# Reworked FFN weight-quantisation stream: buffers, rounding arithmetic, store queue, and overlap with the first FFN block

A Trainium2 kernel in raw Bass for eight cores, reviewed for correctness before it was run.

## The reference

~~~python
import numpy as np
import jax
import jax.numpy as jnp
def _softmax(x, axis=-1):
    return jax.nn.softmax(x, axis=axis)
def _gelu(x):
    return jax.nn.gelu(x, approximate=True)
def _silu(x):
    return jax.nn.silu(x)
def _sigmoid(x):
    return jax.nn.sigmoid(x)
def _layernorm(x, axis=-1, eps=1e-5):
    m = jnp.mean(x, axis=axis, keepdims=True)
    v = jnp.var(x, axis=axis, keepdims=True)
    return (x - m) / jnp.sqrt(v + eps)
def _scatter_add(tgt, idx, src, axis=0):
    return tgt.at[idx].add(src)
def _segment_sum(src, seg, n):
    return jax.ops.segment_sum(src, seg, n)
kernel_name = 'mk_seq_postln_d1_jaxref_1024_44a54b'
def setup_inputs(seed: int = 0):
    np.random.seed(seed)
    _w = jnp.asarray
    def _L0_attn_setup():
        import jax, jax.numpy as jnp
        import numpy as np
        import math
        B, T, D = (4, 2048, 1024)
        H = 16
        HD = D // H
        LAT = 128
        ROPE = 32
        EPS = 1e-06
        def rms_norm(x, g):
            rms = jnp.sqrt(jnp.mean(x * x, axis=-1, keepdims=True) + EPS)
            return g * (x / rms)
        key = jax.random.key(seed)
        ks = jax.random.split(key, 7)
        s = lambda fan_in: 1.0 / math.sqrt(fan_in)
        x = jax.random.normal(ks[0], (B, T, D), dtype=jnp.float32)
        Wq = jax.random.normal(ks[1], (D, D), dtype=jnp.float32) * s(D)
        Wkv = jax.random.normal(ks[2], (D, LAT), dtype=jnp.float32) * s(D)
        Wk = jax.random.normal(ks[3], (LAT, H * ROPE), dtype=jnp.float32) * s(LAT)
        Wv = jax.random.normal(ks[4], (LAT, H * (HD - ROPE)), dtype=jnp.float32) * s(LAT)
        Wo = jax.random.normal(ks[5], (D, D), dtype=jnp.float32) * s(D)
        q_g = jnp.ones((HD,), dtype=jnp.float32)
        k_g = jnp.ones((ROPE,), dtype=jnp.float32)
        return {'x': x, 'Wq': Wq, 'Wkv': Wkv, 'Wk': Wk, 'Wv': Wv, 'Wo': Wo, 'q_g': q_g, 'k_g': k_g}
    _L0_attn_in = _L0_attn_setup()
    def _L0_ffn_setup():
        import jax, jax.numpy as jnp
        import numpy as np
        HIDDEN = 1024
        INNER = 4096
        def _weight_quant(w):
            scale = 1.0 / jnp.clip(jnp.mean(jnp.abs(w)), 1e-05)
            wq = jnp.clip(jnp.round(w * scale), -1.0, 1.0) / scale
            return w + jax.lax.stop_gradient(wq - w)
        def _act_quant(x):
            scale = 127.0 / jnp.clip(jnp.max(jnp.abs(x), axis=-1, keepdims=True), 1e-05)
            xq = jnp.clip(jnp.round(x * scale), -128.0, 127.0) / scale
            return x + jax.lax.stop_gradient(xq - x)
        def _bitlinear(x, w):
            return jnp.einsum('bsi,oi->bso', _act_quant(x), _weight_quant(w))
        key = jax.random.key(seed)
        k0, k1, k2, k3 = jax.random.split(key, 4)
        x = jax.random.normal(k0, (4, 2048, HIDDEN), dtype=jnp.float32)
        w_gate = jax.random.normal(k1, (INNER, HIDDEN), dtype=jnp.float32) / np.sqrt(HIDDEN)
        w_up = jax.random.normal(k2, (INNER, HIDDEN), dtype=jnp.float32) / np.sqrt(HIDDEN)
        w_down = jax.random.normal(k3, (HIDDEN, INNER), dtype=jnp.float32) / np.sqrt(INNER)
        return {'x': x, 'w_gate': w_gate, 'w_up': w_up, 'w_down': w_down}
    _L0_ffn_in = _L0_ffn_setup()
    _d = {
        "L0_attn_x": _L0_attn_in["x"],
        "L0_attn_Wq": _L0_attn_in["Wq"],
        "L0_attn_Wkv": _L0_attn_in["Wkv"],
        "L0_attn_Wk": _L0_attn_in["Wk"],
        "L0_attn_Wv": _L0_attn_in["Wv"],
        "L0_attn_Wo": _L0_attn_in["Wo"],
        "L0_attn_q_g": _L0_attn_in["q_g"],
        "L0_attn_k_g": _L0_attn_in["k_g"],
        "L0_ffn_w_gate": _L0_ffn_in["w_gate"],
        "L0_ffn_w_up": _L0_ffn_in["w_up"],
        "L0_ffn_w_down": _L0_ffn_in["w_down"],
    }
    _x0 = _d["L0_attn_x"]
    _d["L0_attn_x"] = jax.random.normal(jax.random.fold_in(jax.random.key(seed), 1), (4, 4096, 1024), dtype=_x0.dtype)
    del _x0
    return _d
def reference(L0_attn_x, L0_attn_Wq, L0_attn_Wkv, L0_attn_Wk, L0_attn_Wv, L0_attn_Wo, L0_attn_q_g, L0_attn_k_g, L0_ffn_w_gate, L0_ffn_w_up, L0_ffn_w_down):
    def _L0_attn_ref(x, Wq, Wkv, Wk, Wv, Wo, q_g, k_g):
        import jax, jax.numpy as jnp
        import numpy as np
        import math
        B, T, D = (4, 2048, 1024)
        H = 16
        HD = D // H
        LAT = 128
        ROPE = 32
        EPS = 1e-06
        def rms_norm(x, g):
            rms = jnp.sqrt(jnp.mean(x * x, axis=-1, keepdims=True) + EPS)
            return g * (x / rms)
        b, t, d = x.shape
        q = (x @ Wq).reshape(b, t, H, HD).transpose(0, 2, 1, 3)
        q = rms_norm(q, q_g)
        kv = x @ Wkv
        k = (kv @ Wk).reshape(b, t, H, ROPE).transpose(0, 2, 1, 3)
        k = rms_norm(k, k_g)
        v_c = (kv @ Wv).reshape(b, t, H, HD - ROPE).transpose(0, 2, 1, 3)
        scores = jnp.einsum('bhtr,bhsr->bhts', q[..., :ROPE], k) / math.sqrt(HD)
        causal = jnp.triu(jnp.ones((t, t), dtype=bool), k=1)
        scores = jnp.where(causal, -jnp.inf, scores)
        probs = jax.nn.softmax(scores, axis=-1)
        out_c = jnp.einsum('bhts,bhsd->bhtd', probs, v_c)
        out = jnp.pad(out_c, ((0, 0), (0, 0), (0, 0), (0, ROPE)))
        out = out.transpose(0, 2, 1, 3).reshape(b, t, d)
        return out @ Wo
    def _L0_ffn_ref(x, w_gate, w_up, w_down):
        import jax, jax.numpy as jnp
        import numpy as np
        HIDDEN = 1024
        INNER = 4096
        def _weight_quant(w):
            scale = 1.0 / jnp.clip(jnp.mean(jnp.abs(w)), 1e-05)
            wq = jnp.clip(jnp.round(w * scale), -1.0, 1.0) / scale
            return w + jax.lax.stop_gradient(wq - w)
        def _act_quant(x):
            scale = 127.0 / jnp.clip(jnp.max(jnp.abs(x), axis=-1, keepdims=True), 1e-05)
            xq = jnp.clip(jnp.round(x * scale), -128.0, 127.0) / scale
            return x + jax.lax.stop_gradient(xq - x)
        def _bitlinear(x, w):
            return jnp.einsum('bsi,oi->bso', _act_quant(x), _weight_quant(w))
        gate = jax.nn.silu(_bitlinear(x, w_gate))
        up = _bitlinear(x, w_up)
        return _bitlinear(gate * up, w_down)
    x = L0_attn_x
    x = _layernorm(x + _L0_attn_ref(x, L0_attn_Wq, L0_attn_Wkv, L0_attn_Wk, L0_attn_Wv, L0_attn_Wo, L0_attn_q_g, L0_attn_k_g), axis=-1)
    x = _layernorm(x + _L0_ffn_ref(x, L0_ffn_w_gate, L0_ffn_w_up, L0_ffn_w_down), axis=-1)
    return x
~~~

## The kernel before

This version passed the check below.

Parts that the change does not touch are left out, as marked.

~~~python
import numpy as np
import concourse.bass as bass
import concourse.mybir as mybir
from contextlib import ExitStack
from concourse.bass_utils import run_bass_kernel_spmd
F32 = mybir.dt.float32
BF16 = mybir.dt.bfloat16
FP8 = mybir.dt.float8e4
AF = mybir.ActivationFunctionType
ALU = mybir.AluOpType
AX = mybir.AxisListType.X
MAGIC = float(np.float32(1.5 * 2 ** 23))
T = 4096
D = 1024
OWN = 2048
INNER = 4096
class Ctr:
    __slots__ = ("h", "v")
    def __init__(self, h):
        self.h = h
        self.v = 0
class Prog:
    ENGS = ("tensor", "vector", "scalar", "gpsimd", "sync")
# ... lines 24 to 26 left out
    def op(self, eng, fn, after=(), inc=None, n=1):
        need = {}
        for tok in after:
            if tok is None:
                continue
            c, v = tok
            if v > self.past[eng].get(id(c), 0) and v > need.get(id(c), (c, 0))[1]:
                need[id(c)] = (c, v)
        for k, (c, v) in need.items():
            self.past[eng][k] = v
        mark = None
        if inc is not None:
            inc.v += n
            mark = (inc, inc.v)
        self.q[eng].append((fn, [(c.h, v) for c, v in need.values()],
                            None if inc is None else (inc.h, n)))
        return mark
    def replay(self, blk):
        def runner(ops):
# ... lines 46 to 59 left out
class Ring:
    def __init__(self, bufs):
        self.bufs = list(bufs)
        self.free = [None] * len(self.bufs)
# ... lines 64 to 77 left out
    def give(self, k, tok):
        self.held[k] = False
        self.free[k] = tok
def build_nc():
    nc = bass.Bass("TRN2", target_bir_lowering=False)
    dx = nc.dram_tensor("xt", [8, 128, 4096], F32, kind="ExternalInput").ap()
    dxo = nc.dram_tensor("xo", [OWN, D], F32, kind="ExternalInput").ap()
    dwq = nc.dram_tensor("wq", [128, 8192], F32, kind="ExternalInput").ap()
    dwkv = nc.dram_tensor("wkv", [128, 1024], F32, kind="ExternalInput").ap()
    dwk = nc.dram_tensor("wk", [128, 512], F32, kind="ExternalInput").ap()
    dwv = nc.dram_tensor("wv", [128, 512], F32, kind="ExternalInput").ap()
    dwo = nc.dram_tensor("woef", [128, 4096], F32, kind="ExternalInput").ap()
    dwf = nc.dram_tensor("wffn", [24, 128, 4096], F32, kind="ExternalInput").ap()
    dgc = nc.dram_tensor("gcol", [128, 2], F32, kind="ExternalInput").ap()
    dgr = nc.dram_tensor("grow", [128, 64], F32, kind="ExternalInput").ap()
    dhf = nc.dram_tensor("hflag", [128, 1], F32, kind="ExternalInput").ap()
    dy = nc.dram_tensor("y", [OWN, D], F32, kind="ExternalOutput").ap()
    sW = nc.dram_tensor("scr_w", [24, 128, 1024], F32, kind="Internal").ap()
    sx1 = nc.dram_tensor("scr_x1", [OWN, D], F32, kind="Internal").ap()
    sxq = nc.dram_tensor("scr_xq", [OWN, D], BF16, kind="Internal").ap()
    P = Prog()
    es = ExitStack()
    with es:
        sem = lambda n: Ctr(es.enter_context(nc.semaphore(n)))
        cT, cA, cV, cG = sem("cT"), sem("cA"), sem("cV"), sem("cG")
        def pe(fn, after=(), sig=False):
            return P.op("tensor", fn, after, cT if sig else None)
        def act(fn, after=()):
            return P.op("scalar", fn, after, cA)
        def dve(fn, after=()):
            return P.op("vector", fn, after, cV)
        def pool(fn, after=()):
            return P.op("gpsimd", fn, after, cG)
        def dma(eng, out, in_, s, after=()):
            return P.op(eng, lambda e: e.dma_start(out=out, in_=in_), after, s, 16)
        def xpose(out, in_, s, after=()):
            return P.op("sync", lambda e: e.dma_start_transpose(out=out, in_=in_), after, s, 16)
        sb = lambda name, shape, dt: es.enter_context(nc.sbuf_tensor(name, shape, dt))
        psb = lambda name, shape, dt: es.enter_context(nc.psum_tensor(name, shape, dt))
        tri = sb("tri", [128, 128], BF16)
        bd32 = sb("bd32", [128, 128], BF16)
        ones32 = sb("ones32", [128, 32], BF16)
        onesf = sb("onesf", [128, 128], F32)
        mhalf = sb("mhalf", [128, 1], F32)
        epsc = sb("epsc", [128, 1], F32)
        gcol = sb("gcol_sb", [128, 2], F32)
        grow = sb("grow_sb", [128, 64], F32)
        hflag = sb("hflag_sb", [128, 1], F32)
        gq = sb("gq", [128, 1], F32)
        negM = sb("negM", [128, 1], F32)
        wabs = sb("wabs", [128, 48], F32)
        wsum = sb("wsum", [128, 3], F32)
        swb = sb("swb", [128, 3], F32)
        wthr = sb("wthr", [128, 6], F32)
        swgu = sb("swgu", [128, 1], F32)
        xsA = sb("xsA", [128, 16], F32)
        xsT = sb("xsT", [128, 16], F32)
        xsC = sb("xsC", [128, 16], F32)
        st6 = sb("st6", [128, 2 * 12], F32)
        mv = sb("mv", [128, 2 * 4], F32)
        sm = sb("sm", [128, 4], F32)
        am = sb("am", [128, 2 * 16], F32)
        fs = sb("fs", [128, 2 * 16], F32)
# ... lines 141 to 145 left out
        R = sb("R", [128, 17408], F32)
        S = sb("S", [128, 8192], F32)
        rv = lambda a, n: R[:, a:a + n]
        h0 = [rv(0, 4096), rv(4096, 4096)]
        hE = rv(8192, 2048).bitcast(BF16)
        NW = 4
        wbuf4 = [rv(10240 + 1024 * k, 1024) for k in range(NW)]
        wbuf = [w.bitcast(FP8) for w in wbuf4]
        hm = [rv(14336 + 512 * k, 512) for k in range(2)]
        hq = [rv(15360 + 512 * k, 512).bitcast(BF16) for k in range(2)]
        tg = [rv(16384 + 512 * k, 512) for k in range(2)]
        NF, KEEP = 6, 2
        fw = [rv(2048 * k, 2048) for k in range(NF)]
        fq4 = [rv((12288, 12800, 16896)[k], 512) for k in range(3)]
        fq = [q.bitcast(FP8) for q in fq4]
        fb = rv(13312, 1024).bitcast(BF16)
        junk = rv(14336, 1024).bitcast(BF16)
        kvT = [rv(15360 + 256 * k, 256).bitcast(BF16) for k in range(2)]
        wkv = rv(15872, 512).bitcast(BF16)
        wk = rv(16384, 256).bitcast(BF16)
        wv = rv(16640, 256).bitcast(BF16)
        wq = S[:, 0:4096].bitcast(BF16)
        xt = [S[:, 4096:6144].bitcast(BF16), S[:, 6144:8192].bitcast(BF16)]
        xqT = [S[:, 1024 * k:1024 * k + 1024].bitcast(BF16) for k in range(2)]
        woef = S[:, 2048:4096].bitcast(BF16)
        r_t = [S[:, 4096:5120], sb("r_t1", [128, D], F32)[:]]
        n_t = S[:, 5120:6144]
        xq_t = S[:, 6144:6656].bitcast(BF16)
        outcT = S[:, 6656:7680].bitcast(BF16)
        dsb = S[:, 7680:8192]
        pvb = sb("pvb", [128, 512], F32)[:]
        att = ExitStack()
        es.enter_context(att)
        ab = lambda name, shape, dt: att.enter_context(nc.sbuf_tensor(name, shape, dt))
        khat = ab("khat", [128, 4 * T], BF16)
        vtok = ab("vtok", [128, 32 * 512], BF16)
        qn = ab("qn", [128, 4 * OWN], BF16)
        NPT = 3
        PT = [ab(f"PT{k}", [128, 2048], BF16) for k in range(NPT)]
        sq = [PT[0][:, 512 * k:512 * k + 512] for k in range(4)]
        lnb = [PT[1][:, 1024 * k:1024 * k + 1024].bitcast(F32) for k in range(2)]
        rsb = [PT[2][:, 1024 * k:1024 * k + 1024].bitcast(F32) for k in range(2)]
        qS, qW, qWo = sem("qS"), sem("qW"), sem("qWo")
        dma("sync", gcol[:], dgc, qS)
        dma("sync", grow[:], dgr, qS)
        t_small = dma("sync", hflag[:], dhf, qS)
        dma("gpsimd", wkv, dwkv, qW)
        dma("gpsimd", wk, dwk, qW)
        t_w = dma("gpsimd", wv, dwv, qW)
        pool(lambda e: e.memset(mhalf[:], -0.5))
        t_eps = pool(lambda e: e.memset(epsc[:], 1e-6))
        pool(lambda e: e.memset(onesf[:], 1.0))
        pool(lambda e: e.memset(ones32[:], 1.0))
        t = pool(lambda e: e.memset(tri[:], 1.0))
        pool(lambda e: e.affine_select(tri[:], tri[:], [[1, 128]], ALU.is_ge, 0.0,
                                       base=0, channel_multiplier=-1), [t])
        t = pool(lambda e: e.memset(bd32[:], 1.0))
        for j in range(4):
            t = pool(lambda e, j=j: e.affine_select(
                bd32[:, 32 * j:32 * j + 32], bd32[:, 32 * j:32 * j + 32], [[0, 32]],
                ALU.is_ge, 0.0, base=-32 * j, channel_multiplier=1), [t])
            t = pool(lambda e, j=j: e.affine_select(
                bd32[:, 32 * j:32 * j + 32], bd32[:, 32 * j:32 * j + 32], [[0, 32]],
                ALU.is_ge, 0.0, base=32 * j + 31, channel_multiplier=-1), [t])
        t_const = t
        t = dve(lambda e: e.scalar_tensor_tensor(gq[:], gcol[:, 0:1], 0.125, gcol[:, 1:2],
                                                 ALU.mult, ALU.mult), [t_small])
        t = dve(lambda e: e.tensor_mul(grow[:, 0:32], grow[:, 0:32], grow[:, 32:64]), [t_small])
        t = dve(lambda e: e.tensor_reduce(negM[:], grow[:, 0:32], AX, ALU.max,
                                          apply_absolute_value=True), [t])
        t_gq = dve(lambda e: e.tensor_scalar_mul(
            negM[:], negM[:], -1.01 * 0.125 * 8.0 * float(np.sqrt(32.0))), [t])
        qF = [sem(f"qF{k}") for k in range(NF)]
        qFo = [sem(f"qFo{k}") for k in range(3)]
        wring = Ring([w[:] for w in ps_w])
        def f0_items(wi):
            return ([("sum", wi, j) for j in range(16)]
                    + [("keep", wi, j) for j in range(16 - KEEP, 16)]
                    + [("quant", wi, j) for j in range(16 - KEEP)])
        fill = [it for wi in range(3) for it in f0_items(wi)]
        order = [("x", 0, 0), ("x", 0, 1)] + [("wq", q, 0) for q in range(4)]
        for c5 in range(8):
            n = (10, 5)[c5 % 2]
            order += fill[:n]
            fill = fill[n:]
        order += fill
        loads = [it for it in order if it[0] != "keep"]
        def src_of(it):
            kind, a, b = it
            if kind == "x":
                return dx[a][:, b * 2048:b * 2048 + 2048]
            if kind == "wq":
                return dwq[:, a * 2048:a * 2048 + 2048]
            return dwf[8 * a + b // 2][:, (b % 2) * 2048:(b % 2) * 2048 + 2048]
        t_x, t_wq = [None] * 8, None
        xt_free = [None, None]
        t_wready = [[] for _ in range(3)]
        slots = list(range(NF))
        slot_of, t_ld, s_free = {}, {}, [None] * NF
        t_fq = [None] * 3
        st = {"load": 0, "item": 0, "q": 0, "scl": None, "sum": [], "junk": None, "fb": None}
        outs = []
        def stream_prefetch():
            while st["load"] < len(loads) and slots:
                k = slots.pop(0)
                it = loads[st["load"]]
                t_ld[it] = dma("sync", fw[k], src_of(it), qF[k], [s_free[k]])
                slot_of[it] = k
                st["load"] += 1
        def stream_out(upto):
            while len(outs) > upto:
                outs.pop(0)()
        def stream_step():
            nonlocal t_wq
            if st["item"] >= len(order):
                return
            it = order[st["item"]]
            st["item"] += 1
            kind, a, b = it
            key = it if kind != "keep" else ("sum", a, b)
            stream_prefetch()
            k = slot_of[key]
            if kind == "x":
                xx = xt[a % 2][:, b * 2048:b * 2048 + 2048]
                t = dve(lambda e, k=k, xx=xx: e.tensor_copy(xx, fw[k]),
                        [t_ld[key], xt_free[a % 2]])
                t_x[a] = t
            elif kind == "wq":
                ww = wq[:, a * 2048:a * 2048 + 2048]
                t = t_wq = dve(lambda e, k=k, ww=ww: e.tensor_copy(ww, fw[k]), [t_ld[key]])
            elif kind == "sum":
                n = 16 * a + b
                if b % 3 == 0:
                    t = dve(lambda e, k=k, n=n: e.tensor_reduce(
                        wabs[:, n:n + 1], fw[k], AX, ALU.add, apply_absolute_value=True),
                        [t_ld[key]])
                else:
                    t = st["junk"] = act(lambda e, k=k, n=n: e.activation(
                        junk, fw[k], AF.Abs, accum_out=wabs[:, n:n + 1]),
                        [t_ld[key], st["junk"]])
                st["sum"].append(t)
                if b == 15:
                    t2 = dve(lambda e, a=a: e.tensor_reduce(
                        wsum[:, a:a + 1], wabs[:, 16 * a:16 * a + 16], AX, ALU.add), st["sum"])
                    w = wring.take()
                    t2 = pe(lambda e, w=w, a=a: e.matmul(
                        wring.bufs[w][:, 0:1], onesf[:], wsum[:, a:a + 1], start=True, stop=True),
                        [t2, wring.free[w], t_const], True)
                    t2 = dve(lambda e, w=w, a=a: e.tensor_scalar(
                        swb[:, a:a + 1], wring.bufs[w][:, 0:1], 1.0 / float(INNER * D), 1e-5,
                        ALU.mult, ALU.max), [t2])
                    wring.give(w, t2)
                    dve(lambda e, a=a: e.tensor_scalar_mul(
                        wthr[:, 2 * a:2 * a + 1], swb[:, a:a + 1], 0.5), [t2])
                    st["scl"] = dve(lambda e, a=a: e.tensor_scalar_mul(
                        wthr[:, 2 * a + 1:2 * a + 2], swb[:, a:a + 1], -0.5), [t2])
                    st["sum"] = []
            else:
                o = st["q"] % 3
                st["q"] += 1
                t = dve(lambda e, k=k, a=a: e.tensor_scalar(
                    fb, fw[k], wthr[:, 2 * a + 1:2 * a + 2], None, ALU.is_lt),
                    [t_ld[key], st["scl"], st["fb"]])
                t = st["fb"] = dve(lambda e, k=k, o=o, a=a: e.scalar_tensor_tensor(
                    fq[o], fw[k], wthr[:, 2 * a:2 * a + 1], fb,
                    ALU.is_gt, ALU.subtract, saturate=False), [t, t_fq[o]])
                def out(a=a, b=b, o=o, t=t):
                    t_fq[o] = dma("scalar", sW[8 * a + b // 2, :,
                                               (b % 2) * 512:(b % 2) * 512 + 512],
                                  fq4[o], qFo[o], [t])
                    t_wready[a].append(t_fq[o])
                stream_out(1)
                outs.append(out)
            if kind != "sum" or b < 16 - KEEP:
                s_free[k] = t
                slots.append(k)
            stream_prefetch()
        def stream_until(kind, a):
            while any(it[:2] == (kind, a) for it in order[st["item"]:]):
                stream_step()
        banks = Ring(sc4 + [ps_den[:], ps_pv[:]])
        def bank():
            k = banks.take()
            return k, banks.bufs[k]
        sq_free, n_sq = [None] * 4, [0]
        rs_free, n_rs = [None] * 2, [0]
        def squares(parts):
            res = []
            for (tt, pp) in parts:
                i = n_sq[0] % 4
                n_sq[0] += 1
                res.append((i, act(lambda e, i=i, pp=pp: e.activation(
                    sq[i], pp, AF.Square), [tt, sq_free[i]])))
            return res
        def inv_rms(t_sq, inv):
            b2, p2 = bank()
            for n, (i, tt) in enumerate(t_sq):
                t2 = pe(lambda e, i=i, n=n, p2=p2: e.matmul(
                    p2, bd32[:], sq[i], start=(n == 0), stop=(n == len(t_sq) - 1)),
                    [tt, banks.free[b2], t_const], n == len(t_sq) - 1)
            for i, tt in t_sq:
                sq_free[i] = t2
            k = n_rs[0] % 2
            n_rs[0] += 1
            t3 = act(lambda e, k=k, p2=p2: e.activation(
                lnb[k], p2, AF.Ln, bias=epsc[:, 0:1], scale=inv), [t2, t_eps])
            banks.give(b2, t3)
            t4 = act(lambda e, k=k: e.activation(rsb[k], lnb[k], AF.Exp, scale=-0.5),
                     [t3, rs_free[k]])
            return k, t4
        t_kv, t_last = [None] * 8, [None] * 8
        qXc = [sem("qXc0"), sem("qXc1")]
        def load_x(c5):
            t_x[c5] = dma("gpsimd", xt[c5 % 2], dx[c5], qXc[c5 % 2], [xt_free[c5 % 2]])
        def latent(c5):
            if c5 == 0:
# ... lines 362 to 373 left out
        def queries(c5, gi):
# ... lines 375 to 393 left out
            rs_free[k] = ends["q"] = dve(lambda e: e.scalar_tensor_tensor(
                qn[:, co:co + 512], p1, gq[:, 0:1], rsb[k], ALU.mult, ALU.mult), [t4, t_gq])
            banks.give(qs[0][0], ends["q"])
        def keys_values(c5, hc):
            kb = kvT[c5 % 2]
            b1, p1 = bank()
            t1 = pe(lambda e: e.matmul(
                p1, wk[:, hc * 128:(hc + 1) * 128], kb, start=True, stop=True),
                [t_kv[c5], banks.free[b1]], True)
            t_sq = squares([(t1, p1)])
            b3, p3 = bank()
            t3 = t_last[c5] = pe(lambda e: e.matmul(
                p3, kb[:, hc * 128:(hc + 1) * 128], wv, start=True, stop=True),
                [banks.free[b3]], True)
            yield
            k, t4 = inv_rms(t_sq, 1.0 / 32.0)
# ... lines 410 to 420 left out
        latent(0)
        stream_until("wq", 3)
        for c5 in range(8):
            jobs = [queries(c5, gi) for gi in range(4)] if c5 % 2 == 0 else []
            jobs += [keys_values(c5, hc) for hc in range(4)]
            for n, job in enumerate(jobs):
                next(job)
                if old:
                    next(old)
                stream_step()
                if n % 4 == 1:
                    stream_step()
                if old:
                    next(old, None)
                old = job
                if n == len(jobs) - 2 and c5 < 7:
                    latent(c5 + 1)
                if c5 < 6 and n == (4 if c5 % 2 == 0 else 0):
                    if c5 % 2 == 0:
                        load_x(c5 + 2)
                    elif c5 > 0:
                        load_x(c5 + 2)
        next(old)
        next(old, None)
        t_khat, t_v, t_q = ends["k"], ends["v"], ends["q"]
        t_proj = [t_khat, t_v, t_q, (cT, cT.v), (cA, cA.v)]
        t_wo = dma("gpsimd", woef, dwo, qWo, t_proj)
        PSr = ps_sc.rearrange("p (j n) -> p j n", j=4)
        PTr = [p.rearrange("p (j n) -> p j n", j=4) for p in PT]
        pt_free = [list(t_proj) for _ in range(NPT)]
        sc_free = [list(t_proj) for _ in range(2)]
        den_free = pv_free = t_proj
        qXo, qX1s, qXqs = [sem("qXo0"), sem("qXo1")], sem("qX1s"), sem("qXqs")
        t_xo = [None] * 16
        t_x1s = [None] * 16
        t_xqs = [None] * 16
        t_outc = [None] * 4
        r_free = [list(t_proj), []]
        wo_pend = []
        ln_stores = []
        def layernorm_stats(src, p):
            tt = []
            for hh in range(2):
                tt.append(dve(lambda e, hh=hh: e.bn_stats(
                    st6[:, 12 * p + 6 * hh:12 * p + 6 * hh + 6], src[hh][0]), [src[hh][1]]))
            t1 = dve(lambda e: e.bn_aggr(mv[:, 4 * p:4 * p + 2], st6[:, 12 * p:12 * p + 12]), tt)
            t2 = pool(lambda e: e.tensor_scalar(mv[:, 4 * p + 3:4 * p + 4],
                                                mv[:, 4 * p + 1:4 * p + 2], 1e-5, None,
                                                ALU.add), [t1])
            return pool(lambda e: e.tensor_tensor(mv[:, 4 * p + 2:4 * p + 3],
                                                  mv[:, 4 * p + 3:4 * p + 4], mhalf[:],
                                                  ALU.pow), [t2])
        def load_xo(ti):
            t_xo[ti] = dma("sync", r_t[ti % 2], dxo[ti * 128:ti * 128 + 128, :], qXo[ti % 2],
                           r_free[ti % 2])
        def wo_ln1(ti):
            i4 = ti % 4
            rt = r_t[ti % 2]
            state = {}
            def project(fh):
                flush()
                b = wring.take()
                for g in range(4):
                    t = pe(lambda e, g=g, b=b: e.matmul(
                        wring.bufs[b], outcT[:, g * 512 + i4 * 128:g * 512 + i4 * 128 + 128],
                        woef[:, g * D + fh * 512:g * D + fh * 512 + 512],
                        start=(g == 0), stop=(g == 3)),
# ... lines 488 to 493 left out
            def norm1():
                t_rs = layernorm_stats([state[0], state[1]], 0)
                state["n"] = dve(lambda e: e.tensor_scalar(
                    rt, rt, mv[:, 0:1], mv[:, 2:3], ALU.subtract, ALU.mult), [t_rs])
            def quant():
                t = dve(lambda e: e.tensor_reduce(sm[:, 0:1], rt, AX, ALU.max,
                                                  apply_absolute_value=True), [state["n"]])
# ... lines 501 to 563 left out
        LAG = 2
# ... lines 565 to 568 left out
        def attention():
            pend = []
            n_step = 0
            for tc in range(4):
                for gi in range(4):
                    smax = 8 * tc + 8
                    for sc in range(smax):
# ... lines 576 to 620 left out
                        yield 1
                for ti in range(4 * tc, 4 * tc + 4):
                    wo_pend.extend(wo_ln1(ti))
            for a, b in pend:
                den_mms(*a)
                pv_mms(*b)
            for bk in sc4:
                wring.add(bk, (cA, cA.v))
            for bk in (ps_den[:], ps_pv[:]):
                wring.add(bk, (cV, cV.v))
            t_att_end.extend([(cT, cT.v), (cA, cA.v), (cV, cV.v), (cG, cG.v)])
            att.close()
            att_over[0] = True
            while wo_pend:
                wo_step(1)
                yield 3
        qWf = [sem(f"qWf{k}") for k in range(NW)]
        w_up = [s for io in range(8) for s in (io, 8 + io)]
        w_down = [16 + s for s in range(8)]
        wlist = (w_up + w_down) * 8
        t_wl = [None] * len(wlist)
        w_free = [[] for _ in range(NW)]
        nwl, nw = [0], [0]
        t_f0 = []
        qXt = [sem("qXt0"), sem("qXt1")]
        qX1 = [sem("qX1a"), sem("qX1b")]
        qY = [sem("qYa"), sem("qYb")]
        qH = [sem("qH0"), sem("qH1")]
        tg_free, hm_free, hq_free = [None] * 2, [None] * 2, [None] * 2
        xqT_free = [None, None]
        t_xqT = [None, None]
        t_xs = [None] * 8
        n_u, n_q = [0], [0]
        post = []
        def flush():
            while post:
                post.pop(0)()
        def load_w(upto):
            while nwl[0] < min(upto, len(wlist)):
                n = nwl[0]
                k = n % NW
                t_wl[n] = dma("sync", wbuf4[k], sW[wlist[n]], qWf[k], w_free[k])
                nwl[0] += 1
        class HSet:
            def __init__(self, h, e, sems):
                self.h = h
                self.hqT = [e, h[0][:, 0:2048].bitcast(BF16)]
                self.x1 = [h[1][:, 2048 + 1024 * i:3072 + 1024 * i] for i in range(2)]
                self.free = [[], []]
                self.x1_free = [[], []]
                self.e_free = []
        def prologue(u):
            k = u % 2
            for i in range(2):
                ti = 2 * u + i
                t_xqT[i] = xpose(
                    xqT[k][:, i * 1024:(i + 1) * 1024].rearrange("p (c n) -> p c n", c=8),
                    sxq[ti * 128:ti * 128 + 128, :], qXt[i],
                    [t_xqs[ti], xqT_free[k]] + t_f0 + t_proj)
            sl = slice(2 * u, 2 * u + 2)
            t = dve(lambda e: e.tensor_scalar_mul(xsC[:, sl], xsA[:, sl], 1.0 / 127.0), t_f0)
            t1 = dve(lambda e: e.tensor_scalar(xsT[:, sl], xsC[:, sl], swb[:, 0:1], 0.5,
                                               ALU.mult, ALU.mult), [t])
            t = dve(lambda e: e.tensor_mul(xsC[:, sl], xsC[:, sl], xsC[:, sl]), [t1])
            t_xs[u] = dve(lambda e: e.tensor_scalar(xsC[:, sl], xsC[:, sl], swgu[:, 0:1], None,
                                                    ALU.mult), [t])
            t_in[u] = [t_xqT[0], t_xqT[1]]
        t_in = [None] * 9
        def try_prologue(u):
            if u < 8 and t_in[u] is None and ln_done[0] >= 2 * u + 2:
                prologue(u)
            return u < 8 and t_in[u] is not None
        def up(u, hs, between=()):
            t_am = []
            between = list(between)
            for io in range(8):
                load_w(nw[0] + NW)
                if io == 1:
                    put_stores()
                if io >= 4:
                    try_prologue(u + 1)
                kk = [nw[0] % NW, (nw[0] + 1) % NW]
                tw = [t_wl[nw[0]], t_wl[nw[0] + 1]]
                nw[0] += 2
                for i in range(2):
                    ti = 2 * u + i
                    res = []
                    for w in range(2):
                        b = wring.take()
                        for c in range(8):
                            t = pe(lambda e, c=c, b=b, kw=kk[w], i=i: e.matmul(
                                wring.bufs[b],
                                xqT[u % 2][:, i * 1024 + c * 128:i * 1024 + c * 128 + 128],
                                wbuf[kw][:, c * 512:(c + 1) * 512],
                                start=(c == 0), stop=(c == 7)),
                                [wring.free[b], tw[w]] + t_in[u] if c == 0 else [], c == 7)
                            if c == 3:
                                flush()
# ... lines 719 to 799 left out
        def down(u, hs, out, between=()):
# ... lines 801 to 807 left out
            for fh in range(2):
                acc = [wring.take(), wring.take()]
                for kk in range(4):
# ... lines 811 to 819 left out
                    for i in range(2):
                        b = acc[i]
                        for c in range(8):
# ... lines 823 to 828 left out
                            if c % 4 == 3:
                                if c == 3:
                                    flush()
                                if c == 7 and kk == 3:
                                    def evict(b=b, i=i, fh=fh, t=t):
                                        hf = hs.x1[i][:, fh * 512:fh * 512 + 512]
                                        t2 = dve(lambda e: e.scalar_tensor_tensor(
                                            hf, wring.bufs[b],
                                            fs[:, 16 * (u % 2) + 8 + i:16 * (u % 2) + 9 + i], hf,
                                            ALU.mult, ALU.add), [t, t_x1[i], out["s"]])
                                        wring.give(b, t2)
                                        t_r2[i][fh] = t2
                                    evict()
                                yield 4
                    w_free[kw] = [t]
            hs.free[0] = hs.free[0] + [t]
            hs.e_free = [t]
            in_down[0] = False
            def norm2(i):
                ti = 2 * u + i
                p = 1
                t_rs = layernorm_stats([(hs.x1[i][:, hh * 512:hh * 512 + 512], t_r2[i][hh])
                                        for hh in range(2)], p)
                t = dve(lambda e: e.tensor_scalar(
                    hs.x1[i], hs.x1[i], mv[:, 4 * p:4 * p + 1], mv[:, 4 * p + 2:4 * p + 3],
                    ALU.subtract, ALU.mult), [t_rs])
                def store():
                    ty = dma("sync", dy[ti * 128:ti * 128 + 128, :], hs.x1[i], qY[i], [t])
                    hs.x1_free[i] = [ty]
                    t_y.append(ty)
                later.append(store)
            norm2(0)
            yield 0
            norm2(1)
            yield 0
        def put_stores():
            while later:
                later.pop(0)()
        t_y = []
        later = []
        setA = HSet(h0, hE, None)
        def ffn():
            u = 0
            t_f0.extend(t_wready[0] + t_wready[1] + t_wready[2])
            t_f0.extend([(cV, cV.v), (cG, cG.v)])
            for k in range(NW):
                w_free[k] = list(t_f0)
            setA.free = [list(t_f0), list(t_f0)]
            setA.e_free = list(t_f0)
            tg_free[:] = hm_free[:] = [(cV, cV.v)] * 2
            hq_free[:] = [(cV, cV.v)] * 2
            t = dve(lambda e: e.scalar_tensor_tensor(swgu[:], swb[:, 0:1], 0.5, swb[:, 1:2],
                                                     ALU.mult, ALU.mult), t_f0)
            t_f0.append(t)
            load_w(NW)
            while u < 8 and not att_over[0]:
                while not try_prologue(u):
                    yield None
                t_am = yield from up(u, setA)
                parts, out = quant_parts(u, setA, t_am)
                for p in parts[:2]:
                    p()
                yield -16
                yield from down(u, setA, out, parts[2:])
                u += 1
            if u == 8:
                return
            hB = [sb("hB0", [128, 4096], F32), sb("hB1", [128, 4096], F32)]
            setB = HSet([hB[0][:], hB[1][:]], sb("hBE", [128, 4096], BF16)[:], None)
            setB.free = [list(t_att_end), list(t_att_end)]
            setB.e_free = list(t_att_end)
            wlist[nw[0]:] = w_up + (w_up + w_down) * (7 - u) + w_down
            sets = [setB, setA]
            last = None
            for v in range(u, 8):
                hs = sets[(v - u) % 2]
                while not try_prologue(v):
                    yield None
                between = []
                if last is not None:
                    between, out = quant_parts(last[0], last[1], last[2])
                t_am = yield from up(v, hs, between)
                if last is not None:
                    yield from down(last[0], last[1], out)
                last = (v, hs, t_am)
            parts, out = quant_parts(last[0], last[1], last[2])
            for p in parts[:2]:
                p()
            yield from down(last[0], last[1], out, parts[2:])
            put_stores()
        ffn_on = [False]
        ffn_it = [None]
        RATE = 7.0
        credit = 0.0
        n_part = 0
        for part in attention():
            n_part += 1
            if st["item"] < len(order):
                if n_part % 3 != 0 or n_part > 32:
                    stream_step()
                if st["item"] >= len(order):
                    stream_out(0)
            elif ffn_it[0] is None:
                ffn_it[0] = ffn()
                ffn_on[0] = True
            if ffn_it[0] is not None:
                credit += RATE / 2.0 * part
                while credit > 0:
                    y = next(ffn_it[0], None)
                    if y is None:
                        credit = 0.0
                        break
                    credit = credit - y if y >= 0 else y
        while st["item"] < len(order):
            stream_step()
        stream_out(0)
        if ffn_it[0] is None:
            ffn_it[0] = ffn()
        for _ in ffn_it[0]:
            pass
        P.op("sync", None, t_y)
        with nc.Block() as blk:
            P.replay(blk)
    return nc
_NC_CACHE = None
def _get_nc():
    global _NC_CACHE
    if _NC_CACHE is None:
        _NC_CACHE = build_nc()
    return _NC_CACHE
def kernel(L0_attn_x, L0_attn_Wq, L0_attn_Wkv, L0_attn_Wk, L0_attn_Wv, L0_attn_Wo,
           L0_attn_q_g, L0_attn_k_g, L0_ffn_w_gate, L0_ffn_w_up, L0_ffn_w_down):
# ... lines 961 to 974 left out
    gcol = np.ascontiguousarray(np.stack([np.tile(qg, 4), np.tile(kg, 4)], axis=1))
    grow = np.ascontiguousarray(np.tile(np.concatenate([qg, kg])[None, :], (128, 1)))
# ... lines 977 to 1003 left out
~~~

## The change

The change makes ternary weight quantisation cheaper and lets the FFN start earlier. Each block is scaled by the reciprocal of the mean, clamped below at -1, rounded by an int8 write, then clamped above at 1 into fp8. A seventh load slot and a third kept block cut reloads. The down-projection weights are quantised late, through two slots that the first `up` pass does not need. Each weight load now waits only for the stores of its own matrix.

~~~diff
--- before.py
+++ after.py
@@ -5,8 +5,9 @@
 from concourse.bass_utils import run_bass_kernel_spmd
 F32 = mybir.dt.float32
 BF16 = mybir.dt.bfloat16
 FP8 = mybir.dt.float8e4
+I8 = mybir.dt.int8
 AF = mybir.ActivationFunctionType
 ALU = mybir.AluOpType
 AX = mybir.AxisListType.X
 MAGIC = float(np.float32(1.5 * 2 ** 23))
@@ -116,20 +117,18 @@
         psb = lambda name, shape, dt: es.enter_context(nc.psum_tensor(name, shape, dt))
         tri = sb("tri", [128, 128], BF16)
         bd32 = sb("bd32", [128, 128], BF16)
         ones32 = sb("ones32", [128, 32], BF16)
-        onesf = sb("onesf", [128, 128], F32)
         mhalf = sb("mhalf", [128, 1], F32)
         epsc = sb("epsc", [128, 1], F32)
         gcol = sb("gcol_sb", [128, 2], F32)
-        grow = sb("grow_sb", [128, 64], F32)
         hflag = sb("hflag_sb", [128, 1], F32)
         gq = sb("gq", [128, 1], F32)
         negM = sb("negM", [128, 1], F32)
         wabs = sb("wabs", [128, 48], F32)
         wsum = sb("wsum", [128, 3], F32)
         swb = sb("swb", [128, 3], F32)
-        wthr = sb("wthr", [128, 6], F32)
+        wscl = sb("wscl", [128, 3], F32)
         swgu = sb("swgu", [128, 1], F32)
         xsA = sb("xsA", [128, 16], F32)
         xsT = sb("xsT", [128, 16], F32)
         xsC = sb("xsC", [128, 16], F32)
@@ -153,18 +152,21 @@
         wbuf = [w.bitcast(FP8) for w in wbuf4]
         hm = [rv(14336 + 512 * k, 512) for k in range(2)]
         hq = [rv(15360 + 512 * k, 512).bitcast(BF16) for k in range(2)]
         tg = [rv(16384 + 512 * k, 512) for k in range(2)]
-        NF, KEEP = 6, 2
-        fw = [rv(2048 * k, 2048) for k in range(NF)]
-        fq4 = [rv((12288, 12800, 16896)[k], 512) for k in range(3)]
+        NF, KEEP = 7, 3
+        fw = [rv(2048 * k, 2048) for k in range(NF)] + [rv(14336, 2048)]
+        qb = sb("qb", [128, 2048], F32)
+        fq4 = [qb[:, 512 * k:512 * k + 512] for k in range(3)]
         fq = [q.bitcast(FP8) for q in fq4]
-        fb = rv(13312, 1024).bitcast(BF16)
+        fi = qb[:, 1536:2048].bitcast(I8)
         junk = rv(14336, 1024).bitcast(BF16)
         kvT = [rv(15360 + 256 * k, 256).bitcast(BF16) for k in range(2)]
         wkv = rv(15872, 512).bitcast(BF16)
         wk = rv(16384, 256).bitcast(BF16)
         wv = rv(16640, 256).bitcast(BF16)
+        onesf = rv(16896, 128)
+        grow = rv(17024, 64)
         wq = S[:, 0:4096].bitcast(BF16)
         xt = [S[:, 4096:6144].bitcast(BF16), S[:, 6144:8192].bitcast(BF16)]
         xqT = [S[:, 1024 * k:1024 * k + 1024].bitcast(BF16) for k in range(2)]
         woef = S[:, 2048:4096].bitcast(BF16)
@@ -186,16 +188,16 @@
         lnb = [PT[1][:, 1024 * k:1024 * k + 1024].bitcast(F32) for k in range(2)]
         rsb = [PT[2][:, 1024 * k:1024 * k + 1024].bitcast(F32) for k in range(2)]
         qS, qW, qWo = sem("qS"), sem("qW"), sem("qWo")
         dma("sync", gcol[:], dgc, qS)
-        dma("sync", grow[:], dgr, qS)
+        dma("sync", grow, dgr, qS)
         t_small = dma("sync", hflag[:], dhf, qS)
         dma("gpsimd", wkv, dwkv, qW)
         dma("gpsimd", wk, dwk, qW)
         t_w = dma("gpsimd", wv, dwv, qW)
         pool(lambda e: e.memset(mhalf[:], -0.5))
         t_eps = pool(lambda e: e.memset(epsc[:], 1e-6))
-        pool(lambda e: e.memset(onesf[:], 1.0))
+        pool(lambda e: e.memset(onesf, 1.0))
         pool(lambda e: e.memset(ones32[:], 1.0))
         t = pool(lambda e: e.memset(tri[:], 1.0))
         pool(lambda e: e.affine_select(tri[:], tri[:], [[1, 128]], ALU.is_ge, 0.0,
                                        base=0, channel_multiplier=-1), [t])
@@ -214,9 +216,9 @@
         t = dve(lambda e: e.tensor_reduce(negM[:], grow[:, 0:32], AX, ALU.max,
                                           apply_absolute_value=True), [t])
         t_gq = dve(lambda e: e.tensor_scalar_mul(
             negM[:], negM[:], -1.01 * 0.125 * 8.0 * float(np.sqrt(32.0))), [t])
-        qF = [sem(f"qF{k}") for k in range(NF)]
+        qF = [sem(f"qF{k}") for k in range(NF + 1)]
         qFo = [sem(f"qFo{k}") for k in range(3)]
         wring = Ring([w[:] for w in ps_w])
         def f0_items(wi):
             return ([("sum", wi, j) for j in range(16)]
@@ -224,13 +226,16 @@
                     + [("quant", wi, j) for j in range(16 - KEEP)])
         fill = [it for wi in range(3) for it in f0_items(wi)]
         order = [("x", 0, 0), ("x", 0, 1)] + [("wq", q, 0) for q in range(4)]
         for c5 in range(8):
-            n = (10, 5)[c5 % 2]
+            n = (7, 3)[c5 % 2]
             order += fill[:n]
             fill = fill[n:]
         order += fill
         loads = [it for it in order if it[0] != "keep"]
+        n_main = order.index(("quant", 2, 0))
+        n_mainl = loads.index(("quant", 2, 0))
+        n_sums = order.index(("sum", 2, 15))
         def src_of(it):
             kind, a, b = it
             if kind == "x":
                 return dx[a][:, b * 2048:b * 2048 + 2048]
@@ -239,23 +244,24 @@
             return dwf[8 * a + b // 2][:, (b % 2) * 2048:(b % 2) * 2048 + 2048]
         t_x, t_wq = [None] * 8, None
         xt_free = [None, None]
         t_wready = [[] for _ in range(3)]
-        slots = list(range(NF))
-        slot_of, t_ld, s_free = {}, {}, [None] * NF
+        slots, slots2 = list(range(NF)), [NF]
+        slot_of, t_ld, s_free = {}, {}, [None] * (NF + 1)
         t_fq = [None] * 3
-        st = {"load": 0, "item": 0, "q": 0, "scl": None, "sum": [], "junk": None, "fb": None}
-        outs = []
+        st = {"proj": False, "load": 0, "item": 0, "q": 0, "scl": None, "sum": [], "junk": None, "fi": None}
         def stream_prefetch():
-            while st["load"] < len(loads) and slots:
-                k = slots.pop(0)
+            while st["load"] < len(loads):
+                main = st["load"] < n_mainl
+                free = slots if main else slots2
+                if not free or not (main or st["proj"] and st["item"] > n_sums):
+                    return
+                k = free.pop(0)
                 it = loads[st["load"]]
-                t_ld[it] = dma("sync", fw[k], src_of(it), qF[k], [s_free[k]])
+                t_ld[it] = dma("sync", fw[k], src_of(it), qF[k],
+                               [s_free[k]] + ([] if main else t_proj + [st["junk"]]))
                 slot_of[it] = k
                 st["load"] += 1
-        def stream_out(upto):
-            while len(outs) > upto:
-                outs.pop(0)()
         def stream_step():
             nonlocal t_wq
             if st["item"] >= len(order):
                 return
@@ -288,39 +294,36 @@
                     t2 = dve(lambda e, a=a: e.tensor_reduce(
                         wsum[:, a:a + 1], wabs[:, 16 * a:16 * a + 16], AX, ALU.add), st["sum"])
                     w = wring.take()
                     t2 = pe(lambda e, w=w, a=a: e.matmul(
-                        wring.bufs[w][:, 0:1], onesf[:], wsum[:, a:a + 1], start=True, stop=True),
+                        wring.bufs[w][:, 0:1], onesf, wsum[:, a:a + 1], start=True, stop=True),
                         [t2, wring.free[w], t_const], True)
                     t2 = dve(lambda e, w=w, a=a: e.tensor_scalar(
                         swb[:, a:a + 1], wring.bufs[w][:, 0:1], 1.0 / float(INNER * D), 1e-5,
                         ALU.mult, ALU.max), [t2])
                     wring.give(w, t2)
-                    dve(lambda e, a=a: e.tensor_scalar_mul(
-                        wthr[:, 2 * a:2 * a + 1], swb[:, a:a + 1], 0.5), [t2])
-                    st["scl"] = dve(lambda e, a=a: e.tensor_scalar_mul(
-                        wthr[:, 2 * a + 1:2 * a + 2], swb[:, a:a + 1], -0.5), [t2])
+                    st["scl"] = dve(lambda e, a=a: e.reciprocal(
+                        wscl[:, a:a + 1], swb[:, a:a + 1]), [t2])
                     st["sum"] = []
             else:
                 o = st["q"] % 3
                 st["q"] += 1
                 t = dve(lambda e, k=k, a=a: e.tensor_scalar(
-                    fb, fw[k], wthr[:, 2 * a + 1:2 * a + 2], None, ALU.is_lt),
-                    [t_ld[key], st["scl"], st["fb"]])
-                t = st["fb"] = dve(lambda e, k=k, o=o, a=a: e.scalar_tensor_tensor(
-                    fq[o], fw[k], wthr[:, 2 * a:2 * a + 1], fb,
-                    ALU.is_gt, ALU.subtract, saturate=False), [t, t_fq[o]])
-                def out(a=a, b=b, o=o, t=t):
-                    t_fq[o] = dma("scalar", sW[8 * a + b // 2, :,
-                                               (b % 2) * 512:(b % 2) * 512 + 512],
-                                  fq4[o], qFo[o], [t])
-                    t_wready[a].append(t_fq[o])
-                stream_out(1)
-                outs.append(out)
+                    fi, fw[k], wscl[:, a:a + 1], -1.0, ALU.mult, ALU.max),
+                    [t_ld[key], st["scl"], st["fi"]])
+                t2 = st["fi"] = dve(lambda e, o=o: e.tensor_scalar(
+                    fq[o], fi, 1.0, None, ALU.min, saturate=False), [t, t_fq[o]])
             if kind != "sum" or b < 16 - KEEP:
                 s_free[k] = t
-                slots.append(k)
+                if k < NF and st["load"] < n_mainl:
+                    slots.append(k)
+                elif k in (4, NF):
+                    slots2.append(k)
             stream_prefetch()
+            if kind in ("keep", "quant"):
+                t_fq[o] = dma("sync", sW[8 * a + b // 2, :, (b % 2) * 512:(b % 2) * 512 + 512],
+                              fq4[o], qFo[o], [t2])
+                t_wready[a].append(t_fq[o])
         def stream_until(kind, a):
             while any(it[:2] == (kind, a) for it in order[st["item"]:]):
                 stream_step()
         banks = Ring(sc4 + [ps_den[:], ps_pv[:]])
@@ -426,10 +429,9 @@
             for n, job in enumerate(jobs):
                 next(job)
                 if old:
                     next(old)
-                stream_step()
-                if n % 4 == 1:
+                if n % 5 != 4:
                     stream_step()
                 if old:
                     next(old, None)
                 old = job
@@ -443,8 +445,9 @@
         next(old)
         next(old, None)
         t_khat, t_v, t_q = ends["k"], ends["v"], ends["q"]
         t_proj = [t_khat, t_v, t_q, (cT, cT.v), (cA, cA.v)]
+        st["proj"] = True
         t_wo = dma("gpsimd", woef, dwo, qWo, t_proj)
         PSr = ps_sc.rearrange("p (j n) -> p j n", j=4)
         PTr = [p.rearrange("p (j n) -> p j n", j=4) for p in PT]
         pt_free = [list(t_proj) for _ in range(NPT)]
@@ -658,9 +661,12 @@
         def load_w(upto):
             while nwl[0] < min(upto, len(wlist)):
                 n = nwl[0]
                 k = n % NW
-                t_wl[n] = dma("sync", wbuf4[k], sW[wlist[n]], qWf[k], w_free[k])
+                while wlist[n] >= 16 and st["item"] < len(order):
+                    stream_step()
+                t_wl[n] = dma("sync", wbuf4[k], sW[wlist[n]], qWf[k],
+                              w_free[k] + t_wready[wlist[n] // 8])
                 nwl[0] += 1
         class HSet:
             def __init__(self, h, e, sems):
                 self.h = h
@@ -675,9 +681,9 @@
                 ti = 2 * u + i
                 t_xqT[i] = xpose(
                     xqT[k][:, i * 1024:(i + 1) * 1024].rearrange("p (c n) -> p c n", c=8),
                     sxq[ti * 128:ti * 128 + 128, :], qXt[i],
-                    [t_xqs[ti], xqT_free[k]] + t_f0 + t_proj)
+                    [t_xqs[ti], xqT_free[k]] + t_proj)
             sl = slice(2 * u, 2 * u + 2)
             t = dve(lambda e: e.tensor_scalar_mul(xsC[:, sl], xsA[:, sl], 1.0 / 127.0), t_f0)
             t1 = dve(lambda e: e.tensor_scalar(xsT[:, sl], xsC[:, sl], swb[:, 0:1], 0.5,
                                                ALU.mult, ALU.mult), [t])
@@ -868,24 +874,24 @@
         later = []
         setA = HSet(h0, hE, None)
         def ffn():
             u = 0
-            t_f0.extend(t_wready[0] + t_wready[1] + t_wready[2])
-            t_f0.extend([(cV, cV.v), (cG, cG.v)])
+            t_f0.extend([(cV, cV.v), (cG, cG.v), (cA, cA.v)])
             for k in range(NW):
                 w_free[k] = list(t_f0)
             setA.free = [list(t_f0), list(t_f0)]
-            setA.e_free = list(t_f0)
-            tg_free[:] = hm_free[:] = [(cV, cV.v)] * 2
-            hq_free[:] = [(cV, cV.v)] * 2
+            tg_free[:] = [(cV, cV.v)] * 2
             t = dve(lambda e: e.scalar_tensor_tensor(swgu[:], swb[:, 0:1], 0.5, swb[:, 1:2],
                                                      ALU.mult, ALU.mult), t_f0)
             t_f0.append(t)
-            load_w(NW)
             while u < 8 and not att_over[0]:
                 while not try_prologue(u):
                     yield None
+                load_w(NW)
                 t_am = yield from up(u, setA)
+                if u == 0:
+                    setA.e_free = [(cV, cV.v)]
+                    hm_free[:] = hq_free[:] = [(cV, cV.v)] * 2
                 parts, out = quant_parts(u, setA, t_am)
                 for p in parts[:2]:
                     p()
                 yield -16
@@ -918,18 +924,15 @@
             put_stores()
         ffn_on = [False]
         ffn_it = [None]
         RATE = 7.0
-        credit = 0.0
-        n_part = 0
+        credit = items = 0.0
         for part in attention():
-            n_part += 1
-            if st["item"] < len(order):
-                if n_part % 3 != 0 or n_part > 32:
-                    stream_step()
-                if st["item"] >= len(order):
-                    stream_out(0)
-            elif ffn_it[0] is None:
+            items += 0.2 if ffn_on[0] else 0.65
+            while items >= 1.0:
+                items -= 1.0
+                stream_step()
+            if st["item"] >= n_main and ffn_it[0] is None:
                 ffn_it[0] = ffn()
                 ffn_on[0] = True
             if ffn_it[0] is not None:
                 credit += RATE / 2.0 * part
@@ -938,11 +941,8 @@
                     if y is None:
                         credit = 0.0
                         break
                     credit = credit - y if y >= 0 else y
-        while st["item"] < len(order):
-            stream_step()
-        stream_out(0)
         if ffn_it[0] is None:
             ffn_it[0] = ffn()
         for _ in ffn_it[0]:
             pass
~~~

## The check

The check is the build for the chip, then a run in the instruction-level simulator with its race detector on. The run must end, and the outputs must be finite and agree with the reference within bounds. The ways it can end:

A. it passes
B. a data race: two accesses to the same memory (SBUF, PSUM or DRAM) that nothing orders, a PSUM bank conflict among them
C. a semaphore race: a wait that different increments can meet, or an increment or clear that is not ordered with a wait and can change what the wait sees
D. deadlock or hang: instructions wait on each other for ever, whether the build finds the cycle, the simulator stops, or the run times out
E. NaN or inf turns up in an output or on the way
F. wrong values: finite, but they differ from the reference by more than the check allows
G. a read of memory that was never written or still holds another tile's data, or an access out of bounds
H. the build refuses the kernel: no space, an operand or instruction that the hardware rules do not allow, or a check of the builder such as low-precision accumulation
I. the chip stops the program with an error

## The review, before the run

**Late slots against FFN buffers (highest risk).** `fw[7] = rv(14336, 2048)` covers `junk`, `kvT`, `wkv`, and later `hm` and `hq`. `fw[4]` is R[8192:10240], exactly `hE`. Both stay in use after the FFN starts at `n_main` = 6+32+32+19 = 89.
- The first load into slot 7 waits for `t_proj + [st["junk"]]`. Prefetch opens at the start of the step for `("sum", 2, 15)`, before that step emits its reduction. Since 15 % 3 == 0, that reduction runs on Vector and writes no `junk`. The last `junk` writer is therefore sum 14, already recorded.
- `kvT` and `wkv` are read by PE in the projection; `(cT, cT.v)` in `t_proj` covers them.
- The wait for `hm`, `hq` and `hE` is set after `up(0)`. In `up(0)` at io=7, `nw` is 14 and `load_w(18)` reaches `wlist[16] >= 16`, which drains every remaining quant item. `(cV, cV.v)` then covers all Vector reads of both slots.
- This rests on `up` never touching `hm`, whose use is in lines not shown. Splitting `tg_free` from `hm_free` fits that. This place deserves the least trust.

**Main slots.** Slots 0-3 become `h0`; slots 5 and 6 become `wbuf`. At item 89 every main load has been consumed, and `t_f0` holds cV, cG and cA. A slot freed after `st["load"]` reaches `n_mainl` is dropped unless it is 4 or 7. Each freed slot is refilled at once before that point, so slot 4 always ends in `slots2`.

**Prefetch starvation.** The projection takes 4*(7+4) = 44 steps after the first 6 items, so item is 50 when `st["proj"]` is set. No `quant(2, *)` lookup can come before its load. At 0.65 per part the FFN starts near part 60 of more than 320, so the path with `att_over` at u=0 is not reached.

**qb.** `fi` is rewritten after `st["fi"]`, and `fq[o]` after `t_fq[o]`. The store waits for `t2`. `s_free[k] = t` is right, since only the first Vector op reads `fw[k]`.

**DRAM scratch.** `load_w` adds `t_wready[wlist[n] // 8]`. Lists 0 and 1 hold all 16 stores at item 89; list 2 is completed by the forced drain.

**Semaphores.** There are eight `qF` for eight slots. Each reload follows a consumer of the previous load. Each `qFo[o]` store follows completion of the previous one through `fq[o]` reuse. No two transfers on one `qF` or `qFo` counter overlap.

**Deadlock.** Every token names an operation already emitted, and queues run in emission order. Moving the stores to sync closes no cycle.

**PSUM.** The last sum's matmul now falls near part 55. `project` flushes before it takes a bank, so one bank of `wring` should remain. `take` is not shown.

**onesf and grow.** They sit at 16896..17088, past `wv` and inside `tg[1]`. The last `onesf` matmul is followed by the Vector op that reads its result, and `tg_free` waits for cV.

**xpose without `t_f0`.** `xqT` overlaps only `wq`; `t_proj` covers it.

**Space.** Large tensors now take about 210,944 bytes per partition, `qb` included. Small ones take about 1.4 to 1.7 KB. The Trainium skill's SBUF page gives about 208 KiB usable, or 212,992 bytes. It fits narrowly, assuming the omitted lines after `fs` allocate only PSUM.

**Numerics.** Scaled weights stay far below 127, so int8 does not overflow. The result equals clip(round(w/s)) if the fp32-to-int8 write rounds to nearest; truncation would ruin the weights. The final values -1, 0 and 1 are exact in fp8. Passing `saturate=False` to `tensor_scalar` is new here; the old code used it on `scalar_tensor_tensor`.

Chances: A 0.68, B 0.09, C 0.01, D 0.02, E 0.01, F 0.08, G 0.02, H 0.08, I 0.01.

Forecast: A

## The result

The version passed the check. It also gave the right result on a Trainium2 chip.

## An earlier try

An earlier version of this change failed with a data race:

~~~text
RaceCondition: Single-core race (core 0)
WRITE(R) without proper synchronization with prior op WRITE(R) which is Activation instruction #315, but this WRITE is only synchronized with Activation instructions through #308. The current op is SDMA packets on HWDGE queue of SP (qSPDynamicHW) engines 0,1,2,3,4,5,6,7,8,9,10,11,12,13,14,15 (#126 on engine 0).
Prior Instruction I-12232 : ACT Activation out=[dt.bfloat16@R_set+28672:[[34816, 128], [1, 2048]], dt.float32@wabs_set+42:[[48, 128], [1, 1]]] in=[dt.float32@R_set+8192:[[17408, 128], [1, 2048]], 0, 1, 0] func=ActivationFunctionType.Abs  update:S[cA]++1
Current Instruction I-14632 :  SP DMACopy out=[dt.float32@R_set+14336:[[17408, 128], [1, 2048]]] in=[dt.float32@wffn_set+8388608:[[4096, 128], [1, 2048]]] queue=qSPDynamicHW mode=Copy oob_is_err=True cce_op=AluOpType.bypass single_packet=False ant_dge_precooked=True  update:S[qF7]+=16
~~~

From that version to this one:

~~~diff
--- before.py
+++ after.py
@@ -228,37 +228,38 @@
         order = [("x", 0, 0), ("x", 0, 1)] + [("wq", q, 0) for q in range(4)]
         for c5 in range(8):
             n = (7, 3)[c5 % 2]
             order += fill[:n]
             fill = fill[n:]
         order += fill
         loads = [it for it in order if it[0] != "keep"]
         n_main = order.index(("quant", 2, 0))
         n_mainl = loads.index(("quant", 2, 0))
+        n_sums = order.index(("sum", 2, 15))
         def src_of(it):
             kind, a, b = it
             if kind == "x":
                 return dx[a][:, b * 2048:b * 2048 + 2048]
             if kind == "wq":
                 return dwq[:, a * 2048:a * 2048 + 2048]
             return dwf[8 * a + b // 2][:, (b % 2) * 2048:(b % 2) * 2048 + 2048]
         t_x, t_wq = [None] * 8, None
         xt_free = [None, None]
         t_wready = [[] for _ in range(3)]
         slots, slots2 = list(range(NF)), [NF]
         slot_of, t_ld, s_free = {}, {}, [None] * (NF + 1)
         t_fq = [None] * 3
         st = {"proj": False, "load": 0, "item": 0, "q": 0, "scl": None, "sum": [], "junk": None, "fi": None}
         def stream_prefetch():
             while st["load"] < len(loads):
                 main = st["load"] < n_mainl
                 free = slots if main else slots2
-                if not free or not (main or st["proj"]):
+                if not free or not (main or st["proj"] and st["item"] > n_sums):
                     return
                 k = free.pop(0)
                 it = loads[st["load"]]
                 t_ld[it] = dma("sync", fw[k], src_of(it), qF[k],
                                [s_free[k]] + ([] if main else t_proj + [st["junk"]]))
                 slot_of[it] = k
                 st["load"] += 1
         def stream_step():
             nonlocal t_wq
~~~

## Why

The riskiest place is the late slot `fw[7]`, `rv(14336, 2048)`, which shares its first 1024 columns with `junk`. The earlier try shows what goes wrong there.

In that try the prior op is an ACT `Abs` with its sum in `wabs_set+42`. That is n = 16*2 + 10, so `("sum", 2, 10)`. The racing DMA reads `wffn_set+8388608`, which is block 16, half 0, so `("quant", 2, 0)`, and it uses `qF7`.

The counts explain it. With `KEEP` = 3, `n_mainl` is 6 + 29 + 29 + 16 = 80, and seven slots let loads run ahead. When `("sum", 2, 8)` frees its slot, 73 loads have been consumed. Load 79 then takes that slot, and load 80 takes slot 7 within the same prefetch loop.

At that moment `st["junk"]` can name only `("sum", 2, 8)`. The sums 10, 11, 13 and 14 of matrix 2 still go to ACT and write `junk`. A wait on the latest token cannot cover writers emitted later. That #308 is sum 8 fits this count, but the message does not name it.

The final gate is `st["proj"] and st["item"] > n_sums`, with `n_sums` = 6 + 64 + 15 = 85. `st["item"]` is raised before the first prefetch of a step, so the gate opens at the start of the step for `("sum", 2, 15)`. Since 15 % 3 is 0, that sum runs on Vector, and sum 14 is the last `junk` writer and already recorded. With `>=`, the gate would open at the start of the step for sum 14, with the token still at sum 13; the race would remain (not run).

Other places:

- **`kvT` and `wkv` under `fw[7]`.** The late load also waits for `t_proj`, which holds `(cT, cT.v)` taken after the projection.
- **Slot 4, `hE`.** The race message shows sum 10 reading `R_set+8192`, which is `fw[4]`. That sum is not kept, so slot 4 is released in its step, after `n_mainl`, and goes to `slots2`. Its next load waits for `s_free[4]`.
- **`hm`, `hq` and `hE` against late quants.** `nw` is 14 at io=7 of `up(0)`, so `load_w(18)` reaches `wlist[16]`. The loop `while wlist[n] >= 16 and st["item"] < len(order)` then emits every remaining quant. Only afterwards is `setA.e_free = [(cV, cV.v)]` set, together with `hm_free` and `hq_free`. Both quant operations run on Vector, so cV covers them. Set at FFN start, these tokens would miss the later quants.
- **Scratch weights.** `w_free[k] + t_wready[wlist[n] // 8]` is read at emission. Without the drain loop, list 2 could be partial, and a load could read rows not yet written (not run).
- **`qb`.** `fi` waits for `st["fi"]`, `fq[o]` waits for `t_fq[o]`, and the store waits for `t2`. So each `qFo[o]` has one transfer in flight.
- **`onesf` in `tg[1]`.** The last matmul on it is read by a Vector op, and `tg_free` waits for cV.
- **Numbers.** Clamping at -1, rounding and clamping at 1 equals clip(round) if the int8 write rounds to nearest. The matching result supports this; no output shown isolates the conversion.

The evidence does not settle the path where `att_over[0]` is already set when `ffn()` first tests it. There `e_free`, `hm_free` and `hq_free` would not get these tokens. The FFN starts near part 60 of over 320, so this schedule does not take that path.

## On a chip

A simulator pass leaves open whether the chip's fp32-to-int8 write rounds as the ternary arithmetic needs; no skill page states that conversion. The version gave the right result on a Trainium2 chip, which supports it for these inputs. One correct chip run shows one timing, so the ordering rests on the waits in the code and the race detector.

## The review in hindsight

The forecast was right, and the deciding step was the first one. The review saw that `fw[7]` covers `junk`, and that prefetch "opens at the start of the step for `("sum", 2, 15)`". From 15 % 3 == 0 it concluded that sum 14 is the last `junk` writer and is already recorded. That is the hazard on which the earlier try failed, closed by the gate added since.

The count of `load_w(18)` at io=7 was equally decisive for `hm`, `hq` and `hE`. The review named that area as least trusted because `up` is partly left out; the run found no race there. Its space estimate, 210,944 bytes plus small tensors against 212,992, agrees with a build that found room.

It did not work out how early the load would have been issued without the gate: at the end of the step for `("sum", 2, 8)`, with four ACT sums still to come. That count would have shown how much rests on the gate, but its conclusion does not depend on it.

## What to carry to other kernels

When a prefetch takes over a buffer that other code still uses, a wait on the latest recorded token covers only the accesses emitted so far. Count how many trips ahead the prefetch is issued and list the writers still to be emitted; hold the issue back until the last one is recorded, and make the prefetch wait for each such engine's last token. Check the exact step at which such a gate opens, including whether its counter is raised before or after the test. When a list of completion tokens is read at emission, check that it is already complete there.
